# A change to a kernel

A Trainium2 kernel in raw Bass. Each change is traced through the code before it is run; then its result is given, and at the end why.

## The inputs

From the reference program:

~~~python
kernel_name = 'mk_prb_d1_jaxref_r8_84eb24'
~~~

The reference program's inputs, by name, type and shape:

~~~text
L0_attn_hidden_states: float32 [2, 1024, 256]
L0_attn_basis_q: float32 [64, 256]
L0_attn_phase_q: float32 [256, 64]
L0_attn_amp_q: float32 [256, 64]
L0_attn_basis_k: float32 [64, 256]
L0_attn_phase_k: float32 [256, 64]
L0_attn_amp_k: float32 [256, 64]
L0_attn_basis_v: float32 [64, 256]
L0_attn_phase_v: float32 [256, 64]
L0_attn_amp_v: float32 [256, 64]
L0_attn_basis_o: float32 [64, 256]
L0_attn_phase_o: float32 [256, 64]
L0_attn_amp_o: float32 [256, 64]
L0_ffn_w_norm: float32 [256]
L0_ffn_w_router: float32 [256, 32]
L0_ffn_w_gate: float32 [32, 256, 176]
L0_ffn_w_up: float32 [32, 256, 176]
L0_ffn_w_down: float32 [32, 176, 256]
L0_ffn_sw_gate: float32 [256, 704]
L0_ffn_sw_up: float32 [256, 704]
L0_ffn_sw_down: float32 [704, 256]
L0_ffn_w_shared_gate: float32 [256, 1]
~~~

## The kernel

This version passes the check below. Parts that the changes do not touch are left out, as marked.

~~~python
from contextlib import ExitStack
import concourse.bass as bass
from concourse import mybir
FP32 = mybir.dt.float32
BF16 = mybir.dt.bfloat16
U32 = mybir.dt.uint32
ALU = mybir.AluOpType
ACT = mybir.ActivationFunctionType
AX = mybir.AxisListType
P = 128
BATCH, SEQ, HID = 2, 1024, 256
TOK = BATCH * SEQ
TILES = TOK // P
HC = HID // P
HEADS, HD, HARM = 16, 16, 64
GH = 4
# ... lines 17 to 19 left out
N = 512
QH = SEQ // N
STEPS = QH * KT
EXPERTS, TOPK, FF, CAP = 32, 4, 176, 128
SLOTS = EXPERTS * CAP
# ... lines 25 to 28 left out
BLK = TOK // N
# ... lines 30 to 46 left out
def build(nc, x, bq, pq, aq, bk, pk, ak, bv, pv, av, bo, po, ao, w_norm, w_router, w_gate, w_up,
          w_down, sw_gate, sw_up, sw_down, w_sg, out):
    ctx = ExitStack()
    with ctx:
        def sb(name, shape, dt=FP32):
            return ctx.enter_context(nc.sbuf_tensor(name, shape, dt))
        def sem(name):
            return ctx.enter_context(nc.semaphore(name))
# ... lines 55 to 57 left out
        slot_x = nc.dram_tensor("slot_x", (SLOTS, HID), FP32).ap()
        slot_y = nc.dram_tensor("slot_y", (SLOTS + 1, HID), FP32).ap()
        res = sb("res", [P, TILES, HID])
        wide = sb("wide", [P, GROUPS * SEQ])
        xn = wide[:, 0:TILES * HID].rearrange("p (t h) -> p t h", t=TILES)
        xnT = wide[:, TILES * HID:2 * TILES * HID].rearrange("p (c t) -> p c t", c=HC)
        attT = wide[:, :].rearrange("p (g t) -> p g t", g=GROUPS)
        xf = sb("xf", [P, TILES, HID])
# ... lines 66 to 73 left out
        sw_dn = sb("sw_dn", [FCH[0], len(FCH), HID])
        ident = sb("ident", [P, P])
        ident_b = sb("ident_b", [P, P], BF16)
        before = sb("before", [P, P], BF16)
        ones_b = sb("ones_b", [P, P], BF16)
        bT = sb("bT", [P, 2, HC, P])
        wq = sb("wq", [P, HID])
        wk = sb("wk", [P, HID])
        wv = sb("wv", [P, HID])
        wo = sb("wo", [P, HID])
        boT = sb("boT", [P, HG, P])
        wr = sb("wr", [P, HC, EXPERTS + 1])
        rt = sb("rt", [P, 2, N])
        rvo = sb("rvo", [P, N])
        rem = sb("rem", [P, 2, N])
# ... lines 89 to 101 left out
        iota_e = sb("iota_e", [P, EXPERTS], BF16)
# ... lines 103 to 106 left out
            return probf[:, N * i:N * (i + 1)].rearrange("p (c m h) -> p c m h", c=2, m=4)
        phase, amp, turn, ang, wmat = (holo(i) for i in range(5))
        bo_pad = probf[:, 5 * N:6 * N].rearrange("p (g j d) -> p g j d", g=HG, j=GH)
        basis = probf[:, 6 * N:7 * N].rearrange("p (s h) -> p s h", s=2)
        zeros = probf[:, 7 * N:9 * N]
        wn = probf[:, 9 * N:9 * N + HID]
        parts = [(q_mem, k_mem)[i // 2][:, :].bitcast(BF16)[:, 2 * GH * SEQ + 3 * N * (i % 2):
                                                            2 * GH * SEQ + 3 * N * (i % 2 + 1)]
                 .rearrange("p (s t) -> p s t", s=3) for i in range(4)]
        v_stage = v_stack[:, 1:3, :, :, :].rearrange("p b k j d -> p b (k j d)").rearrange(
            "p b (t h d) -> p b t h d", t=2, h=HEADS)
        rm = wide[:, TILES * HID:2 * TILES * HID]
        onehot = rm[:, 0:1024].bitcast(BF16).rearrange("p (k t e) -> p k t e", k=TOPK, t=TILES)
        def routing(i):
            return rm[:, 1024 + N * i:1024 + N * (i + 1)].rearrange("p (t e) -> p t e", t=TILES)
        probs, rtmp, pos, cum0, cum1 = (routing(i) for i in range(5))
        mask_b = rm[:, 1024 + 5 * N:1024 + 5 * N + N // 2].bitcast(BF16).rearrange("p (t e) -> p t e", t=TILES)
# ... lines 124 to 138 stand in the diff
        out.append(job)
        while at < uses * (i + 1) // len(jobs):
            if at == 16 + LAG + 4:
                out.append(("bias", 0))
            out.append(("use", at))
            at += 1
    return out
JOBS = ("bases", "xT", "weights", "out_basis", "res_qk", "qk", "res_v", "v", "xfT", "logits", "count")
def attend(nc, sem, v):
    names = ("x res wide xn xnT attT xf xfT q_stack k_stack v_stack prob ident ident_b before ones_b bT wq wk wv wo "
             "boT wr rt rvo rem mx nm nmT slot wsel sgate small place bn mv top8 idx8 idxf iota_e eps psum phase amp "
             "turn ang wmat bo_pad basis zeros wn parts v_stage onehot probs rtmp pos cum0 cum1 mask_b slot_x slot_y "
             "v_wide q_parts k_parts")
    (x, res, wide, xn, xnT, attT, xf, xfT, q_stack, k_stack, v_stack, prob, ident, ident_b, before, ones_b, bT, wq, wk,
     wv, wo, boT, wr, rt, rvo, rem, mx, nm, nmT, slot, wsel, sgate, small, place, bn, mv, top8, idx8, idxf, iota_e, eps,
# ... lines 154 to 160 stand in the diff
    pool_step = sem("pool_step")
    const_ok = sem("const_ok")
    dve_step = sem("dve_step")
    pad_ok = sem("pad_ok")
    var_ok = sem("var_ok")
    sqrt_ok = sem("sqrt_ok")
    xn_ok = sem("xn_ok")
    ms_ok = sem("ms_ok")
    rms_ok = sem("rms_ok")
    xf_ok = sem("xf_ok")
    xn_free = sem("xn_free")
    ang_ok = sem("ang_ok")
    sin_ok = sem("sin_ok")
    wmat_ok = sem("wmat_ok")
    job_full = sem("job_full")
    job_free = sem("job_free")
    rem_ok = sem("rem_ok")
    mid_ok = sem("mid_ok")
    low_ok = sem("low_ok")
    low2_ok = sem("low2_ok")
    part_out = [sem(f"part_out{i}") for i in range(4)]
    v_out = [sem(f"v_out{i}") for i in range(2)]
    exp_in = sem("exp_in")
    exp_ok = sem("exp_ok")
    mask_ok = sem("mask_ok")
    stack_in = [sem(f"stack_in{i}") for i in range(3)]
    v_in = [sem(f"v_in{i}") for i in range(3)]
    ones_ok = sem("ones_ok")
    mbank_full = sem("mbank_full")
    mbank_free = sem("mbank_free")
    nm_step = sem("nm_step")
    bias_in = [sem(f"bias_in{h}") for h in range(2)]
    score_ok = sem("score_ok")
    exp_done = sem("exp_done")
    av_done = sem("av_done")
    evac_done = sem("evac_done")
# ... lines 197 to 203 stand in the diff
    J = {e: i for i, e in enumerate(jobs)}
    SBANKS = 3
    units = [("unit", 0, w) for w in range(UNITS)]
    half = UNITS // 2
    ORDER = units[:LAG] + [("turn", -1, 1)] + units[LAG:half + LAG] + [("turn", 0, 0)] + units[half + LAG:]
    START = [u for u in ORDER if u[1] == 0]
    def number(k, use):
        return MBANK * k + (use - 1)
    def stream(G, off):
        return ([(G + 1, off + 1, use) for use in range(EARLY, MBANK)] + [(G + 2, off + 2, use) for use in range(EARLY)])
    def pe_use(pe, k, mod, num, what, fill=None):
        kind, back, w = what
        bank = 2 * (num[1] % 2)
        def begin():
            if num[0] is not None:
                pe.wait_ge(mbank_free, num[0])
        def piece(kh):
# ... lines 221 to 237 left out
    def dve_use(dve, k, num, what, first=False):
        kind, back, w = what
        bank = 2 * (num[1] % 2)
        dve.wait_ge(mbank_full, num[0] + 1)
        if kind == "turn":
            if not first:
# ... lines 244 to 248 left out
        if w % half == half - 1:
# ... lines 250 to 254 left out
            dve.scalar_tensor_tensor(nm[:, h, 1, :, :], m2, -1.0, nm[:, h, 0, :, :],
                                     ALU.mult, ALU.subtract).then_inc(nm_step, 1)
    def start_use(n):
        if n < len(START):
            return 0, n, START[n]
        return 1, n, ORDER[n - len(START)]
    def load(sp, G, buf):
        for st, dram, runs in ((q_stack, q_parts, Q_RUNS), (k_stack, k_parts, K_RUNS)):
            flat = dram.rearrange("g s (d j) t -> g s d (j t)", j=GH)
            for at, lo, n in runs:
                sp.dma_start(st[HD * at:HD * (at + n), buf, :, :].rearrange("p j t -> p (j t)"),
                             flat[bass.ds(G, 1), lo:lo + n, :, :].rearrange("g s d n -> (g s d) n")).then_inc(stack_in[buf], 16)
    def load_v(sp, G, buf):
        vw = v_wide.rearrange("g (t p) n -> g p t n", p=P)
        sp.dma_start(v_stack[:, buf, :, :, :].rearrange("p t j d -> p t (j d)"),
                     vw[bass.ds(G, 1), :, :, :].rearrange("g p t n -> (g p) t n")).then_inc(v_in[buf], 16)
    def bias(sp, G, buf, h):
        use = ORDER.index(("turn", 0, 0)) if h == 0 else MBANK + ORDER.index(("turn", -1, 1))
        sp.wait_ge(mbank_free, number(G, use) + 1)
        for s in range(2):
            sp.dma_start(q_stack[SROWS + s:SROWS + s + 1, buf, 2 * h:2 * h + 2, :].rearrange("a j (t c) -> a (j t) c", t=KT),
# ... lines 276 to 281 stand in the diff
                fill = it + (mod // 3 + 1) if use == 0 else None
                uses += pe_use(pe, k, mod, (number(k, use - 1), (use + 1) % 2), ORDER[use], fill)
        pe.wait_ge(v_in[buf], 16 * (it + (off // 3 + 1)))
        for h in range(2):
            pe.wait_ge(bias_in[h], 16 * BIAS_DMAS * (G + 1))
        for s in range(STEPS):
            qh, kt = s // KT, s % KT
            for j in range(GH):
                u = GH * s + j
                if not (peel == "first" and u < SBANKS):
                    pe.wait_ge(exp_done, GH * STEPS * G + (u - SBANKS + 1))
                pe.matmul(psum[:, 4 + (off + u) % SBANKS, :], k_stack[0:KROWS, buf, j, P * kt:P * (kt + 1)],
                          q_stack[0:KROWS, buf, j, N * qh:N * (qh + 1)], start=True, stop=True).then_inc(score_ok, 1)
                if uses:
                    uses.pop(0)[1]()
                if uses and uses[0][0] == "turn":
                    uses.pop(0)[1]()
                if j == 1 and not (peel == "first" and s == 0):
                    av_step(pe, G, off, s - 1, peel)
    def av_step(pe, G, off, s, peel):
        buf = (off + s // STEPS) % 3
        qh, kt = s % STEPS // KT, s % KT
        pe.wait_ge(exp_done, GH * STEPS * G + GH * (s + 1))
        if kt == 0 and not (peel == "first" and qh == 0):
            pe.wait_ge(evac_done, QH * G + qh)
        for j in range(GH):
            last = pe.matmul(psum[32 * j:32 * (j + 1), 4 + SBANKS, :], v_stack[:, buf, kt, j, :],
                             prob[:, (off * STEPS + s) % 3, j, :], start=(kt == 0), stop=(kt == KT - 1))
        last.then_inc(av_done, 1)
    def act_group(act, G, off, it, peel):
        for s in range(STEPS):
            for j in range(GH):
                u = GH * s + j
                act.wait_ge(score_ok, GH * STEPS * G + (u + 1))
                if j == 0 and not (peel == "first" and s < 3):
                    act.wait_ge(av_done, STEPS * G + (s - 2))
                act.activation(prob[:, (off * STEPS + s) % 3, j, :], psum[:, 4 + (off + u) % SBANKS, :], ACT.Exp,
                               scale=SCALE).then_inc(exp_done, 1)
                if j == 1 and s == 0 and peel != "first":
                    evac(act, G - 1, 1)
                if j == 1 and s == KT:
                    if peel == "first":
                        act.wait_ge(xn_free, BLK)
                    if off == 1:
                        act.wait_ge(routed, 1)
                    evac(act, G, 0)
    def evac(act, G, qh):
        act.wait_ge(av_done, STEPS * G + KT * (qh + 1))
        act.copy(attT[:, bass.ds(G, 1), N * qh:N * (qh + 1)], psum[:, 4 + SBANKS:5 + SBANKS, :]).then_inc(evac_done, 1)
    def groups(eng, run):
        run(0, 0, 0, "first")
        with eng.Fori(0, (GROUPS - 2) // 3) as it:
            for off in range(1, 4):
                run(it * 3 + off, off, it, None)
        run(GROUPS - 1, (GROUPS - 1) % 3, (GROUPS - 1) // 3, "last")
    def low_wait(eng, n):
        if n < 8:
            eng.wait_ge(low_ok, n + 1)
        else:
            eng.wait_ge(low2_ok, n - 7)
    with nc.Block() as block:
        @block.sync
        def _(sp):
# ... lines 345 to 350 stand in the diff
                sp.dma_start(slot_x[N * i:N * (i + 1), :].rearrange("(p r) h -> p (r h)", p=P),
                             zeros).then_inc(zero_out, 16)
            sp.dma_start(slot_y[SLOTS:SLOTS + 1, :], zeros[0:1, 0:HID]).then_inc(zero_out, 16)
            for e in plan:
                if e[0] in ("qk", "low"):
                    n = e[1] - 1 if e[0] == "qk" else e[1]
                    if n < 0 or (e[0] == "qk" and n == 7):
                        continue
                    low_wait(sp, n)
                    b, u = n // 4, n % 4
                    dst = (q_parts, k_parts)[u // 2]
                    for i in range(2):
                        sp.dma_start(dst[HG * (b // 2) + 2 * (u % 2) + i, :, :, N * (b % 2):N * (b % 2 + 1)]
                                     .rearrange("s p t -> p s t"), parts[n % 4][64 * i:64 * (i + 1), :, :]).then_inc(part_out[n % 4], 16)
                elif e[0] == "v":
                    n = e[1]
                    sp.wait_ge(job_free, J[e] + 1)
                    for t in range(2):
                        tile = 2 * n + t
                        row = P * (tile % KT)
                        sp.dma_start(v_wide[HG * (tile // KT):HG * (tile // KT + 1), row:row + P, :].rearrange("g p n -> p g n"),
                                     v_stage[:, n % 2, t, :, :].rearrange("p (g j) d -> p g (j d)", g=HG)).then_inc(v_out[n % 2], 16)
                elif e[0] == "load":
                    if e[1] == 0:
                        for i in range(4):
                            sp.wait_ge(part_out[i], 64)
                    load(sp, e[1], e[1])
                elif e[0] == "load_v":
                    for i in range(2):
                        sp.wait_ge(v_out[i], 64)
# ... lines 381 to 386 stand in the diff
            for i in range(2):
# ... lines 388 to 394 stand in the diff
            for i, (o, n) in enumerate(zip(FOFF, FCH)):
                sp.dma_start(v["sw_dn"][0:n, i, :], v["sw_down"][o:o + n, :]).then_inc(late_in, 16)
            for h in range(2):
                bias(sp, 1, 1, h)
            with sp.Fori(0, (GROUPS - 2) // 3) as it:
                for off in range(1, 4):
                    G = it * 3 + off
                    sp.wait_ge(av_done, STEPS * G + 1)
                    load(sp, (G + 2) % GROUPS, (off + 2) % 3)
                    load_v(sp, (G + 2) % GROUPS, (off + 2) % 3)
                    for h in range(2):
                        bias(sp, G + 1, (off + 1) % 3, h)
            sp.wait_ge(late_in, 16 * 8)
            sp.wait_ge(zero_out, 16 * 9)
            sp.wait_ge(stack_in[GROUPS % 3], 16 * STACK_DMAS * (GROUPS // 3 + 1))
            sp.wait_ge(v_in[GROUPS % 3], 16 * (GROUPS // 3 + 1))
        @block.gpsimd
        def _(pool):
            count = [0]
            def link(ins):
                count[0] += 1
                ins.then_inc(pool_step, 1)
                pool.wait_ge(pool_step, count[0])
# ... lines 418 to 425 left out
                               pattern=[[1, P]], channel_multiplier=-1).then_inc(const_ok, 1)
            halves = ((wq, 64), (wk, 0), (wv, 64), (wo, 0))
            for i, (w, lo) in enumerate(halves):
                pool.wait_ge(const_ok, 4 + i)
                pool.memset(w[lo:lo + 64, :], 0.0).then_inc(const_ok, 1)
            pool.wait_ge(const_ok, 8)
            pool.memset(ones_b[:, :], 1.0).then_inc(const_ok, 1)
            pool.iota(iota_e[:, :], pattern=[[1, EXPERTS]], base=0, channel_multiplier=0,
                      allow_small_or_imprecise_dtypes=True).then_inc(const_ok, 1)
            for i in range(2):
                pool.memset(v_stage[:, i, :, :, HD:32], 1.0).then_inc(const_ok, 1)
            pool.wait_ge(const_ok, CONSTS)
            for buf in range(2):
                pool.memset(k_stack[SROWS:KROWS, buf, :, :], 1.0).then_inc(ones_ok, 1)
                pool.wait_ge(ones_ok, buf + 1)
            for b in range(BLK):
# ... lines 442 to 451 stand in the diff
                sl = slice(TPB * b, TPB * (b + 1))
                blk = [P, TPB, HID]
                count[0] += 1
                pool.tensor_tensor(xf[:, sl, :], xn[:, sl, :], small[:, 7, sl].unsqueeze(2).broadcast_to(blk),
                                   ALU.mult).then_inc(pool_step, 1)
# ... lines 457 to 465 stand in the diff
            cur, nxt, sh = cum0, cum1, 1
            while sh < TILES:
                link(pool.tensor_copy(nxt[:, 0:sh, :], cur[:, 0:sh, :]))
                link(pool.tensor_tensor(nxt[:, sh:, :], cur[:, sh:, :], cur[:, 0:TILES - sh, :], ALU.add))
                cur, nxt, sh = nxt, cur, 2 * sh
            link(pool.tensor_tensor(pos[:, 1:, :], pos[:, 1:, :], cur[:, 0:TILES - 1, :], ALU.add))
            one, two = place[:, 0, :, :], place[:, 1, :, :]
            for k in range(TOPK):
                link(pool.tensor_tensor(rtmp, onehot[:, k, :, :], pos, ALU.mult))
                n = EXPERTS // 2
                while n > 1:
                    link(pool.tensor_tensor(rtmp[:, :, 0:n], rtmp[:, :, 0:n], rtmp[:, :, n:2 * n], ALU.add))
                    n //= 2
                link(pool.tensor_tensor(one[:, k, :], rtmp[:, :, 0], rtmp[:, :, 1], ALU.add))
            link(pool.tensor_scalar(two, one, float(CAP), None, ALU.is_lt))
            link(pool.tensor_tensor(wsel[:, :, :], top8[:, :, 0:TOPK].rearrange("p t k -> p k t"), two, ALU.mult))
            ids = rtmp[:, 0:2, :].rearrange("p a e -> p (a e)").rearrange("p (k t) -> p k t", k=TOPK)
            link(pool.tensor_scalar(ids, idxf[:, :, 0:TOPK].rearrange("p t k -> p k t"), float(CAP), None, ALU.mult))
            link(pool.tensor_tensor(one, one, ids, ALU.add))
            link(pool.tensor_scalar(one, one, float(-SLOTS), None, ALU.add))
            link(pool.tensor_tensor(one, one, two, ALU.mult))
            pool.tensor_scalar(slot[:, :, :], one, float(SLOTS), None, ALU.add).then_inc(routed, 1)
            pool.wait_ge(routed, 1)
            pool.wait_ge(zero_out, 16 * 9)
            for t in range(TILES):
                for k in range(TOPK):
                    pool.indirect_dma_start(out=slot_x, out_offset=bass.IndirectOffsetOnAxis(ap=slot[:, k, t:t + 1], axis=0),
                                            in_=xf[:, t, :], in_offset=None, bounds_check=SLOTS - 1,
                                            oob_is_err=False).then_inc(scattered, 16)
# ... lines 495 to 519 stand in the diff
            late = []
            for e in plan:
                kind = e[0]
                if kind in JOBS:
                    j = J[e]
                    bank = psum[:, 4 + j % 4, :]
                    act.wait_ge(job_full, j + 1)
                if kind == "bases":
                    act.copy(bT[:, :, :, :].rearrange("p s c h -> p (s c h)"), bank).then_inc(job_free, 1)
                elif kind == "weights":
                    for w, lo in ((wq, 0), (wk, 64)):
                        act.copy(w[lo:lo + 64, :].rearrange("p (g d j) -> p g d j", g=HG, d=HD),
                                 psum[lo:lo + 64, 4 + j % 4, 0:HID].rearrange("p (g j d) -> p g d j", g=HG, j=GH))
                    act.copy(wv[0:64, :], psum[0:64, 4 + j % 4, HID:2 * HID])
                    act.copy(wo[64:128, :], psum[64:128, 4 + j % 4, HID:2 * HID]).then_inc(job_free, 1)
                elif kind == "out_basis":
                    act.copy(boT[:, :, :].rearrange("p g h -> p (g h)"), bank).then_inc(job_free, 1)
                elif kind in ("xT", "xfT"):
                    dst = (xnT if kind == "xT" else xfT)[:, e[2], N * e[1]:N * (e[1] + 1)]
                    act.copy(dst, bank).then_inc(job_free, 1)
                elif kind == "res_qk":
                    if e[1] >= 2:
                        act.wait_ge(job_full, J[("qk", 4 * (e[1] - 2) + 3)] + 1)
                    act.copy(rt[:, e[1] % 2, :], bank).then_inc(job_free, 1)
                elif kind == "res_v":
                    if e[1]:
                        act.wait_ge(job_full, J[("v", 2 * e[1] - 1)] + 1)
                    act.copy(rvo[:, :], bank).then_inc(job_free, 1)
                elif kind == "v":
# ... lines 549 to 551 left out
                        act.wait_ge(v_out[n % 2], 32 * (n // 2))
                    act.copy(v_stage[:, n % 2, :, :, 0:HD],
                             bank.rearrange("p (t h d) -> p t h d", t=2, h=HEADS)).then_inc(job_free, 1)
                elif kind == "qk":
                    if e[1] >= 4:
                        act.wait_ge(part_out[e[1] % 4], 32 * (e[1] // 4))
                    act.copy(parts[e[1] % 4][:, 0, :], bank).then_inc(job_free, 1)
                elif kind == "logits":
                    lg = bank.rearrange("p (t e) -> p t e", e=64)
                    act.copy(probs[:, 8 * e[1]:8 * (e[1] + 1), :], lg[:, :, 0:EXPERTS])
                    act.copy(small[:, 9, 8 * e[1]:8 * (e[1] + 1)], lg[:, :, EXPERTS]).then_inc(job_free, 1)
                elif kind == "count":
                    act.copy(((pos, cum0)[e[1]]).rearrange("p t e -> p (t e)"), bank).then_inc(job_free, 1)
                elif kind == "square":
                    for t in range(TILES):
                        act.wait_ge(xn_ok, t + 1)
                        act.activation(xf[:, t, :], xn[:, t, :], ACT.Square, scale=1.0 / 16.0,
# ... lines 569 to 574 stand in the diff
                    act.activation(small[:, 10, :], small[:, 9, :], ACT.Tanh, scale=0.5).then_inc(exp_ok, 1)
                if late and kind != "use":
                    middle(late.pop())
                if kind == "qk":
                    late.append(e[1])
            act.wait_ge(zero_out, 16 * 9)
            act.wait_ge(xf_ok, BLK)
            groups(act, lambda *a: act_group(act, *a))
            evac(act, GROUPS - 1, 1)
        @block.tensor
        def _(pe):
            pe.wait_ge(const_ok, 8)
            for e in plan:
                kind = e[0]
                if kind == "use":
                    k, n, what = start_use(e[1])
                    if e[1] == 0:
                        pe.wait_ge(stack_in[0], 16 * STACK_DMAS)
                        pe.wait_ge(ones_ok, 2)
                    fill = 1 if k == 1 and n == len(START) else None
                    for _, piece in pe_use(pe, k, k, (n - 1 if n >= 2 else None, n), what, fill):
                        piece()
                    continue
                if kind not in JOBS:
                    continue
                j = J[e]
                if j >= 4:
                    pe.wait_ge(job_free, j - 3)
                    if jobs[j - 4][0] == "qk":
# ... lines 604 to 610 stand in the diff
                                                basis[:, s, P * c:P * (c + 1)], ident[:, :])
                elif kind == "weights":
                    pe.wait_ge(wmat_ok, 1)
                    for s in range(2):
                        for c in range(HC):
                            last = pe.transpose(bank[:, P * (2 * s + c):P * (2 * s + c + 1)],
                                                wmat[:, c, 2 * s:2 * s + 2, :], ident[:, :])
                elif kind == "out_basis":
                    pe.wait_ge(wmat_ok, 2)
                    for g in range(HG):
                        last = pe.transpose(bank[:, P * g:P * (g + 1)], bo_pad[:, g, :, :], ident[:, :])
                elif kind in ("xT", "xfT"):
                    src = xn if kind == "xT" else xf
                    if kind == "xT":
                        pe.wait_ge(xn_ok, TPB * (e[1] + 1))
                    else:
                        pe.wait_ge(xf_ok, e[1] + 1)
                    for t in range(TPB):
                        last = pe.transpose(bank[:, P * t:P * (t + 1)],
                                            src[:, TPB * e[1] + t, P * e[2]:P * (e[2] + 1)], ident[:, :])
                elif kind in ("res_qk", "res_v"):
                    pe.wait_ge(job_free, J[("xT", e[1], 1)] + 1)
                    for c in range(HC):
                        last = pe.matmul(bank, bT[:, int(kind == "res_v"), c, :], xnT[:, c, N * e[1]:N * (e[1] + 1)],
# ... lines 635 to 645 stand in the diff
                                         wv[:, :], start=True, stop=True)
                elif kind == "logits":
                    pe.wait_ge(vec_in, 48)
                    pe.wait_ge(job_free, J[("xfT", 2 * e[1] + 1, 1)] + 1)
                    for t in range(8):
                        tt = 8 * e[1] + t
                        for c in range(HC):
                            last = pe.matmul(bank[:, 64 * t:64 * t + EXPERTS + 1], xfT[:, c, P * tt:P * (tt + 1)],
                                             wr[:, c, :], start=(c == 0), stop=(c == HC - 1))
                elif kind == "count":
                    pe.wait_ge(mask_ok, 1)
                    pe.wait_ge(const_ok, 9)
                    last = pe.matmul(bank, (before, ones_b)[e[1]][:, :], mask_b.rearrange("p t e -> p (t e)"),
# ... lines 659 to 665 stand in the diff
        def _(dve):
            steps = [0]
            def link(ins):
                steps[0] += 1
                ins.then_inc(dve_step, 1)
                dve.wait_ge(dve_step, steps[0])
            def inverse_root(var, root, e, tmp, y):
                link(dve.reciprocal(y, root))
                link(dve.tensor_tensor(tmp, y, y, ALU.mult))
                link(dve.scalar_tensor_tensor(tmp, var, e, tmp, ALU.add, ALU.mult))
                link(dve.tensor_scalar(tmp, tmp, -0.5, 1.5, ALU.mult, ALU.add))
                link(dve.tensor_tensor(y, y, tmp, ALU.mult))
            def statistics(i):
                for b in range(2 * i, 2 * i + 2):
                    dve.wait_ge(x_in[b], 16)
                    for t in range(TPB * b, TPB * (b + 1)):
                        last = dve.bn_stats(bn[:, t, :], res[:, t, :])
                link(last)
                for t in range(8 * i, 8 * (i + 1)):
                    last = dve.bn_aggr(mv[:, t, :], bn[:, t, :])
                last.then_inc(var_ok, 1)
            def normalise(i):
                sl = slice(8 * i, 8 * (i + 1))
                dve.wait_ge(sqrt_ok, i + 1)
                inverse_root(mv[:, sl, 1], small[:, 0, sl], LN_EPS, small[:, 1, sl], small[:, 2, sl])
                for t in range(8 * i, 8 * (i + 1)):
                    dve.tensor_scalar(xn[:, t, :], res[:, t, :], mv[:, t, 0:1], small[:, 2, t:t + 1],
                                      ALU.subtract, ALU.mult).then_inc(xn_ok, 1)
            dve.memset(bo_pad, 0.0)
# ... lines 695 to 701 stand in the diff
            link(dve.scalar_tensor_tensor(ang, turn, -TWO_PI_LO, ang, ALU.mult, ALU.add))
# ... lines 703 to 713 stand in the diff
                dve.tensor_tensor(parts[n % 4][:, 2, :], rem[:, n % 2, :], parts[n % 4][:, 1, :],
                                  ALU.subtract).then_inc(low_ok, 1)
            for e in plan:
                kind = e[0]
                if kind == "use":
                    k, n, what = start_use(e[1])
                    dve_use(dve, k, (n, n), what, True)
                elif kind == "qk":
                    n = e[1]
                    dve.wait_ge(job_free, J[e] + 1)
                    if n >= 10:
                        dve.wait_ge(low2_ok, n - 9)
                    elif n >= 2:
                        dve.wait_ge(low_ok, n - 1)
                    dve.tensor_tensor(rem[:, n % 2, :], psum[:, 4 + J[e] % 4, :], parts[n % 4][:, 0, :],
                                      ALU.subtract).then_inc(rem_ok, 1)
                    if 1 <= n < 8:
                        low(n - 1)
                elif e == ("low", 7):
                    low(7)
                elif kind == "rms":
# ... lines 735 to 740 left out
                elif kind == "soft1":
                    dve.wait_ge(job_free, J[("logits", 1)] + 1)
                    link(dve.tensor_reduce(small[:, 8, :], probs, AX.X, ALU.max))
                    dve.tensor_tensor(probs, probs, small[:, 8, :].unsqueeze(2).broadcast_to([P, TILES, EXPERTS]),
                                      ALU.subtract).then_inc(exp_in, 1)
                elif kind == "soft3":
# ... lines 747 to 750 left out
                    link(dve.tensor_tensor(probs, probs, small[:, 12, :].unsqueeze(2).broadcast_to([P, TILES, EXPERTS]), ALU.mult))
# ... lines 752 to 757 left out
                elif kind == "soft4":
                    dve.wait_ge(const_ok, 10)
                    link(dve.tensor_copy(idxf[:, :, :], idx8[:, :, :]))
                    ie = iota_e[:, :].unsqueeze(1).broadcast_to([P, TILES, EXPERTS])
                    for k in range(TOPK):
                        last = dve.tensor_tensor(onehot[:, k, :, :], ie,
                                                 idxf[:, :, k:k + 1].broadcast_to([P, TILES, EXPERTS]), ALU.is_equal)
# ... lines 765 to 768 left out
            def run(G, off, it, peel):
                if peel != "last":
                    for k, mod, use in stream(G, off):
                        dve_use(dve, k, (number(k, use), use + 1), ORDER[use])
            groups(dve, run)
def feed_forward(nc, sem, v):
# ... lines 775 to 808 left out
    per = HID + HC * 2 * FF + 2 * HID
    xb = [qm[:, per * i:per * i + HID] for i in range(4)]
    wgu = [qm[:, per * i + HID:per * i + HID + HC * 2 * FF].rearrange("p (c s f) -> p c s f", c=HC, s=2) for i in range(4)]
    wdn = [qm[0:FHALF, per * (i + 1) - 2 * HID:per * (i + 1)].rearrange("p (c h) -> p c h", c=2) for i in range(4)]
# ... lines 813 to 816 left out
    xbT = [take(HID).rearrange("p (c t) -> p c t", c=HC) for _ in range(2)]
    silu = [take(FF) for _ in range(2)]
    hid = [take(FF) for _ in range(2)]
    hidT = [take(2 * P)[0:FHALF, :].rearrange("p (c t) -> p c t", c=2) for _ in range(2)]
    ysb = [take(HID) for _ in range(2)]
    den = [take(SEQ) for _ in range(2)]
    rc = take(GROUPS * SEQ // 32)
    ssilu = [take(N)[0:FCH[0], :] for _ in range(2)]
    ET = EXPERTS // 4
# ... lines 826 to 830 left out
    def turns(eng, run):
        run(0, "first")
# ... lines 833 to 858 left out
    def down(pe, e, r, lap):
# ... lines 860 to 863 left out
        for c in range(2):
            last = pe.matmul(psum[:, 6 + r % 2, 0:HID], hidT[r % 2][:, c, :], wdn[r][:, c, :],
# ... lines 866 to 877 left out
    def shared_tail(pe, b):
# ... lines 879 to 885 left out
        for i in range(2):
# ... lines 887 to 889 left out
            for t in range(2):
                tt = 2 * i + t
                for f in range(NF):
                    last = pe.matmul(psum[:, 6 + i, HID * t:HID * (t + 1)],
# ... lines 894 to 900 left out
            for t in range(2):
                tt = 2 * i + t
                last = pe.matmul(psum[:, 5, HID * t:HID * (t + 1)], ro[:, P * tt:P * (tt + 1)], wo[:, :],
                                 start=True, stop=True)
            last.then_inc(att_ps, 1)
    with nc.Block() as block:
        @block.sync
        def _(sp):
# ... lines 909 to 913 left out
            def load_up(e, r):
                sp.dma_start(xb[r], xv[bass.ds(e, 1), :, :].rearrange("a p h -> (a p) h")).then_inc(up_in[r], 16)
                for s, w in enumerate((gv, uv)):
# ... lines 917 to 934 left out
            def run(it, peel):
                for r in range(4):
# ... lines 937 to 940 left out
                    if not (peel == "first" and r < 2):
# ... lines 942 to 945 left out
            store(EXPERTS - 2, 2)
            store(EXPERTS - 1, 3)
# ... lines 948 to 952 left out
        def _(pool):
# ... lines 954 to 960 left out
            for i in range(2):
                pool.wait_ge(y_out[i], 16 * EXPERTS // 2)
# ... lines 963 to 970 left out
        def _(act):
            def tokens(e, r):
                act.wait_ge(bufT_ps, e + 1)
                act.copy(xbT[r % 2].rearrange("p c t -> p (c t)"), psum[:, r % 2, 0:HID]).then_inc(bufT_ok, 1)
            def out_rows(e, r, stores):
# ... lines 976 to 978 left out
                act.copy(ysb[r % 2], psum[:, 6 + r % 2, 0:HID]).then_inc(y_ok, 1)
            def run(it, peel):
                for r in range(4):
# ... lines 982 to 986 left out
                    if not (peel == "first" and r < 2):
                        out_rows(e - 2, r, None if peel == "first" else it * 2 + (r // 2 - 1))
# ... lines 989 to 1003 left out
            out_rows(EXPERTS - 2, 0, EXPERTS // 2 - 1)
            out_rows(EXPERTS - 1, 1, EXPERTS // 2 - 1)
            for b in range(1, BLK):
                shared_silu(b)
                out_resonance(b - 1)
            out_resonance(BLK - 1)
        @block.tensor
        def _(pe):
            def run(it, peel):
                for r in range(4):
# ... lines 1014 to 1017 left out
                    if not (peel == "first" and r < 1):
                        hidden_T(pe, e - 1, (r - 1) % 4)
                    if not (peel == "first" and r < 2):
# ... lines 1021 to 1025 left out
            hidden_T(pe, EXPERTS - 1, 3)
            down(pe, EXPERTS - 2, 2, ET - 1)
            down(pe, EXPERTS - 1, 3, ET - 1)
            for b in range(1, BLK):
                shared_gate_up(pe, b)
                if b == 1:
                    pe.wait_ge(norm_ok, GROUPS)
                    pe.wait_ge(y_ok, EXPERTS)
                shared_tail(pe, b - 1)
            shared_tail(pe, BLK - 1)
        @block.vector
        def _(dve):
# ... lines 1038 to 1056 left out
            def run(it, peel):
                for r in range(4):
# ... lines 1059 to 1065 left out
                    if not (peel == "first" and r < 1):
                        hidden_out(e - 1, (r - 1) % 4, not (peel == "first" and r < 3))
            def mix(b):
                for i in range(2):
                    n = 2 * b + i
                    dve.wait_ge(sh_ps, n + 1)
                    for t in range(2):
                        tile = 2 * n + t
                        last = dve.scalar_tensor_tensor(res[:, tile, :], psum[:, 6 + i, HID * t:HID * (t + 1)],
# ... lines 1075 to 1095 left out
            hidden_out(EXPERTS - 1, 3, True)
            for b in range(1, BLK):
                shared_hidden(b)
                mix(b - 1)
            mix(BLK - 1)
# ... lines 1101 to 1105 left out
def kernel(**inputs):
# ... lines 1107 to 1116 left out
    for i, (shape, dtype) in enumerate(_OUTS):
# ... lines 1118 to 1123 left out
~~~

## The check

Each version is built for the chip and then run in the instruction-level simulator with its race detector on. The run must end, and the outputs must be finite and agree with the reference within bounds. A version can fail by a data race, a semaphore race, a deadlock, NaN or inf, wrong values, a read of memory that it has not written, or a refusal by the build. The simulator fills memory that was never written with NaN and refuses most reads of bytes that still belong to an earlier tile. The race detector takes semaphore waits and drains, with what follows from them, as order. Queue order serves between TensorE's matmuls and transposes, except in the row-tile case below; on another engine it does not order a compute instruction's write after an earlier compute instruction's read, whatever the distance. It also counts as data races, when nothing orders them, two engines on one PSUM bank and 32-partition quadrant, reads included; two matmuls from different row tiles of one tiling mode into one bank and quadrant; and two Pool instructions in which different Q7 cores both read or both write the same 16 partitions, the cores being counted from each operand's start partition. A wait on an engine's compute instruction covers its earlier compute instructions. Most reads of SBUF or PSUM bytes last written under another tensor's name are refused, padding included.

## Change 1, to the kernel above

~~~diff
--- before.py
+++ after.py
@@ -124,15 +124,15 @@
         attend(nc, sem, locals())
         feed_forward(nc, sem, locals())
 def schedule():
-    first = [("bases",), ("xT", 0, 0), ("xT", 0, 1), ("weights",), ("out_basis",), ("res_qk", 0)]
-    first += [("qk", n) for n in range(4)] + [("xT", 1, 0), ("xT", 1, 1), ("res_qk", 1)]
-    first += [("qk", n) for n in range(4, 8)] + [("low", 7), ("load", 0)]
-    first += [("res_v", 0), ("v", 0), ("v", 1), ("res_v", 1), ("v", 2), ("v", 3), ("load_v", 0)]
-    jobs = [("xT", 2, 0), ("xT", 2, 1), ("xT", 3, 0), ("xT", 3, 1), ("square",), ("load", 1), ("res_qk", 2)]
-    jobs += [("qk", n) for n in range(8, 12)] + [("res_qk", 3)] + [("qk", n) for n in range(12, 16)] + [("low", 15)]
-    jobs += [("res_v", 2), ("v", 4), ("v", 5), ("res_v", 3), ("v", 6), ("v", 7), ("rms",)]
+    first = [("bases",), ("sin",), ("xT", 0, 0), ("xT", 0, 1), ("res_qk", 0), ("res_v", 0), ("root",), ("weights",),
+             ("out_basis",), ("qk", 0), ("qk", 1), ("v", 0), ("qk", 2), ("qk", 3), ("v", 1), ("xT", 1, 0), ("xT", 1, 1),
+             ("res_qk", 1), ("res_v", 1), ("qk", 4), ("qk", 5), ("v", 2), ("qk", 6), ("qk", 7), ("v", 3), ("low", 7),
+             ("load", 0), ("square",), ("xT", 2, 0), ("xT", 2, 1), ("rms",), ("res_qk", 2), ("res_v", 2), ("load_v", 0),
+             ("xT", 3, 0), ("xT", 3, 1)]
+    jobs = [("qk", 8), ("qk", 9), ("v", 4), ("load", 1), ("qk", 10), ("qk", 11), ("v", 5), ("res_qk", 3), ("res_v", 3)]
     jobs += [("xfT", b, c) for b in range(BLK) for c in range(HC)] + [("logits", 0), ("logits", 1)]
-    jobs += [("soft1",), ("soft2",), ("soft3",), ("soft4",), ("count", 0), ("count", 1)]
+    jobs += [("soft1",), ("qk", 12), ("v", 6), ("soft2",), ("qk", 13), ("soft3",), ("qk", 14), ("v", 7), ("qk", 15),
+             ("low", 15), ("soft4",), ("count", 0), ("count", 1)]
     uses = MBANK - 1 + EARLY
     out, at = list(first), 0
     for i, job in enumerate(jobs):
@@ -154,7 +154,9 @@
      psum, phase, amp, turn, ang, wmat, bo_pad, basis, zeros, wn, parts, v_stage, onehot, probs, rtmp, pos, cum0, cum1,
      mask_b, slot_x, slot_y, v_wide, q_parts, k_parts) = (v[n] for n in names.split())
     x_in = [sem(f"x_in{i}") for i in range(BLK)]
-    holo_in = sem("holo_in")
+    phase_in = sem("phase_in")
+    amp_in = sem("amp_in")
+    basis_in = sem("basis_in")
     vec_in = sem("vec_in")
     late_in = sem("late_in")
     zero_out = sem("zero_out")
@@ -197,7 +199,6 @@
     routed = sem("routed")
     scattered = sem("scattered")
     mats = [(v["pq"], v["aq"]), (v["pk"], v["ak"]), (v["pv"], v["av"]), (v["po"], v["ao"])]
-    HOLO = 2 * len(mats) + 4
     CONSTS = 12
     plan = schedule()
     jobs = [e for e in plan if e[0] in JOBS]
@@ -276,6 +277,8 @@
                          nmT[16 * s:16 * (s + 1), h, :]).then_inc(bias_in[h], 16)
     def pe_group(pe, G, off, it, peel):
         buf = off % 3
+        if off == 2:
+            pe.wait_ge(ones_ok, 3)
         uses = []
         if peel != "last":
             for k, mod, use in stream(G, off):
@@ -345,6 +348,14 @@
             xr = x.rearrange("b s h -> (b s) h").rearrange("(t p) h -> p t h", p=P)
             for i in range(BLK):
                 sp.dma_start(res[:, TPB * i:TPB * (i + 1), :], xr[:, TPB * i:TPB * (i + 1), :]).then_inc(x_in[i], 16)
+            for m, (_, am) in enumerate(mats):
+                sp.dma_start(amp[:, :, m, :], am.rearrange("(c p) h -> p c h", p=P)).then_inc(amp_in, 16)
+            wn_src = v["w_norm"].rearrange("(a h) -> a h", a=1)
+            sp.dma_start(wn, wn_src.broadcast_to([P, HID])).then_inc(vec_in, 16)
+            sp.dma_start(wr[:, :, 0:EXPERTS], v["w_router"].rearrange("(c p) e -> p c e", p=P)).then_inc(vec_in, 16)
+            with nc.allow_non_contiguous_dma(reason="one column of 256 weights"):
+                sp.dma_start(wr[:, :, EXPERTS:EXPERTS + 1],
+                             v["w_sg"].rearrange("(c p) e -> p c e", p=P)).then_inc(vec_in, 16)
             sp.wait_ge(vec_in, 48)
             sp.wait_ge(const_ok, 1)
             for i in range(8):
@@ -381,6 +392,7 @@
                     load_v(sp, 0, 0)
                 elif e[0] == "bias":
                     bias(sp, 0, 0, e[1])
+            bias(sp, 0, 0, 1)
             for i in range(4):
                 sp.wait_ge(part_out[i], 128)
             load(sp, 2, 2)
@@ -388,7 +400,6 @@
                 sp.wait_ge(v_out[i], 128)
             load_v(sp, 1, 1)
             load_v(sp, 2, 2)
-            bias(sp, 0, 0, 1)
             sgu = v["sw_gu"]
             sp.dma_start(sgu[:, :, 0, :], v["sw_gate"].rearrange("(c p) f -> p c f", p=P)).then_inc(late_in, 16)
             sp.dma_start(sgu[:, :, 1, :], v["sw_up"].rearrange("(c p) f -> p c f", p=P)).then_inc(late_in, 16)
@@ -442,10 +453,6 @@
                 pool.wait_ge(xn_ok, TPB * (b + 1))
                 sl = slice(TPB * b, TPB * (b + 1))
                 pool.tensor_tensor(res[:, sl, :], res[:, sl, :], xn[:, sl, :], ALU.add).then_inc(xn_free, 1)
-            for n in range(8, 16):
-                pool.wait_ge(mid_ok, n + 1)
-                pool.tensor_tensor(parts[n % 4][:, 2, :], rem[:, n % 2, :], parts[n % 4][:, 1, :],
-                                   ALU.subtract).then_inc(low2_ok, 1)
             pool.wait_ge(rms_ok, 1)
             pool.wait_ge(vec_in, 48)
             for b in range(BLK):
@@ -457,9 +464,13 @@
                 pool.wait_ge(pool_step, count[0])
                 pool.tensor_tensor(xf[:, sl, :], xf[:, sl, :], wn.unsqueeze(1).broadcast_to(blk),
                                    ALU.mult).then_inc(xf_ok, 1)
+            for n in range(8, 16):
+                pool.wait_ge(mid_ok, n + 1)
+                pool.tensor_tensor(parts[n % 4][:, 2, :], rem[:, n % 2, :], parts[n % 4][:, 1, :],
+                                   ALU.subtract).then_inc(low2_ok, 1)
             for i in range(4):
                 pool.wait_ge(part_out[i], 128)
-            pool.wait_ge(xf_ok, BLK)
+            pool.wait_ge(low2_ok, 8)
             pool.memset(k_stack[SROWS:KROWS, 2, :, :], 1.0).then_inc(ones_ok, 1)
             pool.wait_ge(ones_ok, 3)
             pool.wait_ge(job_free, J[("count", 1)] + 1)
@@ -495,25 +506,15 @@
             pool.wait_ge(scattered, 16 * TOPK * TILES)
         @block.scalar
         def _(act):
-            for m, (ph, am) in enumerate(mats):
-                act.dma_start(phase[:, :, m, :], ph.rearrange("(c p) h -> p c h", p=P)).then_inc(holo_in, 16)
-                act.dma_start(amp[:, :, m, :], am.rearrange("(c p) h -> p c h", p=P)).then_inc(holo_in, 16)
-            act.dma_start(basis[0:64, 0, :], v["bq"]).then_inc(holo_in, 16)
-            act.dma_start(basis[64:128, 0, :], v["bk"]).then_inc(holo_in, 16)
-            act.dma_start(basis[0:64, 1, :], v["bv"]).then_inc(holo_in, 16)
-            act.dma_start(basis[64:128, 1, :], v["bo"]).then_inc(holo_in, 16)
-            wn_src = v["w_norm"].rearrange("(a h) -> a h", a=1)
-            act.dma_start(wn, wn_src.broadcast_to([P, HID])).then_inc(vec_in, 16)
-            act.dma_start(wr[:, :, 0:EXPERTS], v["w_router"].rearrange("(c p) e -> p c e", p=P)).then_inc(vec_in, 16)
-            with nc.allow_non_contiguous_dma(reason="one column of 256 weights"):
-                act.dma_start(wr[:, :, EXPERTS:EXPERTS + 1],
-                              v["w_sg"].rearrange("(c p) e -> p c e", p=P)).then_inc(vec_in, 16)
-            for i in range(2):
+            for m, (ph, _) in enumerate(mats):
+                act.dma_start(phase[:, :, m, :], ph.rearrange("(c p) h -> p c h", p=P)).then_inc(phase_in, 16)
+            for i, w in enumerate(("bq", "bk", "bv", "bo")):
+                act.dma_start(basis[64 * (i % 2):64 * (i % 2 + 1), i // 2, :], v[w]).then_inc(basis_in, 16)
+            def root(i):
                 act.wait_ge(var_ok, i + 1)
                 act.activation(small[:, 0, 8 * i:8 * (i + 1)], mv[:, 8 * i:8 * (i + 1), 1], ACT.Sqrt,
                                bias=eps[:, 0:1]).then_inc(sqrt_ok, 1)
-            act.wait_ge(ang_ok, 1)
-            act.activation(wmat, ang, ACT.Sin).then_inc(sin_ok, 1)
+            root(0)
             def middle(n):
                 act.wait_ge(rem_ok, n + 1)
                 act.copy(parts[n % 4][:, 1, :], rem[:, n % 2, :]).then_inc(mid_ok, 1)
@@ -569,6 +570,11 @@
                                        accum_out=small[:, 4, t:t + 1]).then_inc(ms_ok, 1)
                     act.wait_ge(ms_ok, TILES)
                     act.activation(small[:, 5, :], small[:, 4, :], ACT.Sqrt, bias=eps[:, 1:2]).then_inc(sqrt_ok, 1)
+                elif kind == "sin":
+                    act.wait_ge(ang_ok, 1)
+                    act.activation(wmat, ang, ACT.Sin).then_inc(sin_ok, 1)
+                elif kind == "root":
+                    root(1)
                 elif kind == "soft2":
                     act.wait_ge(exp_in, 1)
                     act.activation(probs, probs, ACT.Exp).then_inc(exp_ok, 1)
@@ -604,7 +610,7 @@
                         pe.wait_ge(rem_ok, jobs[j - 4][1] + 1)
                 bank = psum[:, 4 + j % 4, :]
                 if kind == "bases":
-                    pe.wait_ge(holo_in, 16 * HOLO)
+                    pe.wait_ge(basis_in, 16 * 4)
                     for s in range(2):
                         for c in range(HC):
                             last = pe.transpose(bank[:, P * (2 * s + c):P * (2 * s + c + 1)],
@@ -635,11 +641,11 @@
                                          start=(c == 0), stop=(c == HC - 1))
                 elif kind == "qk":
                     b, u = e[1] // 4, e[1] % 4
-                    pe.wait_ge(job_free, J[("res_qk", b)] + 1)
+                    pe.wait_ge(job_free, max(J[("res_qk", b)], J[("weights",)]) + 1)
                     last = pe.matmul(bank, (wq, wk)[u // 2][:, P * (u % 2):P * (u % 2 + 1)], rt[:, b % 2, :],
                                      start=True, stop=True)
                 elif kind == "v":
-                    pe.wait_ge(job_free, J[("res_v", e[1] // 2)] + 1)
+                    pe.wait_ge(job_free, max(J[("res_v", e[1] // 2)], J[("weights",)]) + 1)
                     for t in range(2):
                         tt = 2 * (e[1] % 2) + t
                         last = pe.matmul(bank[:, HID * t:HID * (t + 1)], rvo[:, P * tt:P * (tt + 1)],
@@ -659,7 +665,6 @@
                                      start=True, stop=True)
                 last.then_inc(job_full, 1)
             pe.wait_ge(job_free, len(jobs))
-            pe.wait_ge(ones_ok, 3)
             groups(pe, lambda *a: pe_group(pe, *a))
             av_step(pe, GROUPS - 1, (GROUPS - 1) % 3, STEPS - 1, "last")
         @block.vector
@@ -695,7 +700,7 @@
             dve.memset(eps[:, 0:1], LN_EPS)
             link(dve.memset(eps[:, 1:2], RMS_EPS))
             statistics(0)
-            dve.wait_ge(holo_in, 16 * HOLO)
+            dve.wait_ge(phase_in, 16 * 4)
             link(dve.tensor_scalar(turn, phase, INV_TWO_PI, 0.25, ALU.mult, ALU.add))
             link(dve.tensor_scalar(turn, turn, ROUND, ROUND, ALU.add, ALU.subtract))
             link(dve.scalar_tensor_tensor(ang, turn, -TWO_PI_HI, phase, ALU.mult, ALU.add))
@@ -703,11 +708,13 @@
             link(dve.tensor_scalar(ang, ang, PI / 2, PI, ALU.add, ALU.min))
             dve.tensor_scalar(ang, ang, -PI, None, ALU.max).then_inc(ang_ok, 1)
             normalise(0)
-            statistics(1)
+            dve.wait_ge(amp_in, 16 * 4)
             dve.wait_ge(sin_ok, 1)
             dve.tensor_tensor(wmat, wmat, amp, ALU.mult).then_inc(wmat_ok, 1)
+            dve.wait_ge(basis_in, 16 * 4)
             dve.tensor_copy(bo_pad[64:128, :, :, 0:HD],
                             basis[64:128, 1, :].rearrange("p (g j d) -> p g j d", g=HG, j=GH)).then_inc(wmat_ok, 1)
+            statistics(1)
             normalise(1)
             def low(n):
                 dve.wait_ge(mid_ok, n + 1)
~~~

### Trace

Step 1, hunks in order.
- `schedule()`: new event order. "sin" and "root" become events, v jobs are interleaved with qk jobs, and qk 12 to 15 fall after the logits.
- Semaphores: `holo_in` becomes `phase_in`, `amp_in`, `basis_in`; `HOLO` goes.
- `pe_group`: `ones_ok` 3 is awaited where `off == 2`; the wait before `groups` goes.
- SP: amp, wn and wr loads move to it. `bias(sp, 0, 0, 1)` moves ahead of `load(sp, 2, 2)`.
- Pool: the eight `low2_ok` subtractions move behind the xf products. The `k_stack` buffer 2 memset waits `low2_ok` 8 instead of `xf_ok` BLK.
- ACT: keeps phase and basis loads; `root(0)` before the plan, `root(1)` and Sin inside it.
- PE: `basis_in` wait; qk and v wait the later of their res job and "weights".
- DVE: split waits; `statistics(1)` now follows the wmat and bo_pad work.

Step 2, start-up cycle. Can ACT and DVE block each other before the plan? DVE runs `statistics(0)`, needs `phase_in` 64, increments `ang_ok`, then `normalise(0)` waits `sqrt_ok` 1, which `root(0)` gives after `var_ok` 1. ACT then takes "bases" (PE needs only `const_ok` 8 and `basis_in` 64) and "sin" (`ang_ok` was already set). DVE's `sin_ok` wait is met. Then wmat, bo_pad and `statistics(1)` give `var_ok` 2. ACT reaches "root" after xT 0 and the res jobs of block 0, which need `xn_ok` 4 from `normalise(0)` only. `root(1)` gives `sqrt_ok` 2 for `normalise(1)`. No cycle.

Step 3, split DMA counts. Phase has four DMAs, amp four, basis four; each wait is 64, the full sum. vec_in keeps three, waited at 48. The wmat product waits `amp_in` and `sin_ok`; the bo_pad copy and the "bases" transposes each wait `basis_in`. Every reader has its own full-count wait, and no wait uses a partial count.

Step 4, PSUM banks of jobs. Indices: bases 0, xT 1 and 2, res_qk 3, res_v 4, weights 5, out_basis 6, qk0 7, qk1 8, v0 9, qk2 10, qk3 11, v1 12. Job 11 reuses qk0's bank: `pe.wait_ge(job_free, j - 3)` plus `rem_ok` 1 order ACT's and DVE's reads first. Job 12 reuses qk1's and waits `rem_ok` 2.

At the tail the order is qk13, qk14, v7, qk15, count0, count1. Count0 waits `rem_ok` 14 and count1 waits `rem_ok` 15. qk15's bank is reused by no job. Can an attention score overwrite it while DVE still reads it for rem 15? `job_free, len(jobs)` covers ACT, and through the `rem_ok` 16 that `middle(15)` waits for before the count copies it covers DVE's read too. Both count jobs also have `pe.wait_ge(mask_ok, 1)`, and the mask comes from onehot, which DVE writes in soft4, after qk15 in DVE's order. The incrementing line falls in the left-out 765 to 768. PE matmuls read `mask_b`, so its producer must follow onehot, hence `soft4`; a wait on it covers rem 15 earlier on DVE.

Step 5, rt and rvo reuse. res_v 1 overwrites rvo after `job_full` of v1, res_v 2 after v3, res_v 3 after v5; in the new list each of those v jobs precedes that res_v. res_qk 2 overwrites rt[0] after qk3, res_qk 3 overwrites rt[1] after qk7. qk 8 to 11 read rt[0] and 12 to 15 rt[1]. No wait looks ahead.

Weights are now after res_qk 0, so a qk waiting only for res_qk 0 would read wq early. `max(J[("res_qk", b)], J[("weights",)]) + 1` and the same in v close that.

Step 6, routing aliases. `rm` is the xnT memory, and qk/v jobs now run after probs are written. Do they read xnT? They read rt and rvo. The xnT readers, res_qk 3 and res_v 3, stand before the xfT jobs and logits, and ACT writes probs only after `job_full` of the logits, which PE reaches later. Disjoint in time.

Step 7, rem, mid, low chain. First trips: ACT runs `middle(0)` at event qk1 and `middle(1)` at v0. DVE at qk1 writes rem[1], then `low(0)` waits `mid_ok` 1; at qk2 it waits `low_ok` 1 before overwriting rem[0]. Middle trip: qk7 is followed by v3, where `middle(7)` runs, so ("low", 7) is satisfied. Upper half: DVE at qk10 waits `low2_ok` 1; Pool needs `mid_ok` 9, and `middle(8)` runs at event qk9. Last: `middle(13)` pops at soft3, waiting `rem_ok` 14, set by DVE at qk13 before its own soft3; `middle(14)` pops at v7, `middle(15)` at ("low", 15). All waits point backwards in the plan.

Step 8, Pool's new order. Pool now blocks on `rms_ok` before low 8. "square" and "rms" are in the first list, before qk8, and need only `xn_ok` 16 and `sqrt_ok` 3. Then xf needs `vec_in`. No qk8 dependence, so Pool arrives. xfT waits `xf_ok`, produced even before low 8.

Step 9, SP stores against ACT. qk12 needs `part_out[0]` 96: low 8, stored at event qk9. qk15 needs low 11, stored at event qk12. SP can stall in `bias` of h = 0 until `mbank_free` for the turn use, issued about four uses earlier in the plan; that use needs only earlier events. v2 waits v0's store, v4 waits v2's; both precede. `load` 0 waits four `part_out` 64 after ("low", 7), the last store.

Step 10, moved bias h = 1. Its wait is on a use that must already lie in the plan, since group 0 awaits `bias_in` before its own stream. k = 1 uses need `stack_in[1]`, and `load` 1 is in the plan. So SP waits for nothing that its later loads must supply.

Step 11, buffer 2 ones. Does anything read k_stack rows SROWS:KROWS of buffer 2 before `off == 2`? The main matmul uses `0:KROWS` with `buf = off % 3`, first 2 at off 2, after the new wait. Buffers 0 and 1 are covered by `ones_ok` 2 at use 0. Groups 0 and 1 run `stream` units on buffer 2, with operand rows left out (221 to 237). Those units compute the maxima that become the bias rows, and group 0's run before any bias is written, so including those rows would already read unwritten memory. They can only use the rows below, loaded under `stack_in`.

The memset overwrites parts bytes: `part_out` 128 on all four implies the stores, hence low2, mid and rem reads are done. Its rows do not meet those of `load(sp, 2, 2)`.

Step 12, DVE reorder. `statistics(1)` uses its own tiles of bn and mv and links between stats and aggregation; Pool adds into res only after `xn_ok` of that block. The bo_pad memset precedes several linked waits, so the copy over it is ordered.

Step 13, weighing. No fault was found. The riskiest new access is the score matmul into qk15's bank, closed by `pe.wait_ge(mask_ok, 1)`; next is the buffer 2 ones read, closed by `pe.wait_ge(ones_ok, 3)` at `off == 2`. The remaining doubt lies in left-out lines. The forecast is a pass.

Verdict before the run: it passes the check (chance of passing: 88 in 100).

### Result

The version passed the check.

## Why change 1 passed

A near version read memory that it had not written, or went out of bounds:

~~~text
RuntimeError: Attempt to read data for sbuf tensor wq (id: 21) accessed memory that's partially uninitialized
~~~

From that version to this one:

~~~diff
--- before.py
+++ after.py
@@ -642,9 +642,9 @@
                 elif kind == "qk":
                     b, u = e[1] // 4, e[1] % 4
-                    pe.wait_ge(job_free, J[("res_qk", b)] + 1)
+                    pe.wait_ge(job_free, max(J[("res_qk", b)], J[("weights",)]) + 1)
                     last = pe.matmul(bank, (wq, wk)[u // 2][:, P * (u % 2):P * (u % 2 + 1)], rt[:, b % 2, :],
                                      start=True, stop=True)
                 elif kind == "v":
-                    pe.wait_ge(job_free, J[("res_v", e[1] // 2)] + 1)
+                    pe.wait_ge(job_free, max(J[("res_v", e[1] // 2)], J[("weights",)]) + 1)
                     for t in range(2):
                         tt = 2 * (e[1] % 2) + t
~~~

The riskiest line is the PE wait for the first "qk" job. `schedule()` now puts ("res_qk", 0) at job 3 and ("weights",) at job 5, with ("qk", 0) at job 7. For job 7 the bank rule waits `job_free` 4, and `J[("res_qk", 0)] + 1` is also 4. Neither reaches 6, the count that ACT gives after copying the weights.

The added `max(J[("res_qk", b)], J[("weights",)]) + 1` makes the wait 6, and the "v" jobs get the same. In the kernel before, "weights" was job 3 and ("res_qk", 0) job 5, so waiting for 6 covered the weights too.

The near version lacks only these two `max` terms. There PE could read `wq` before ACT's `act.copy(w[lo:lo + 64, :]...` wrote partitions 0 to 63. Pool's memset had filled 64 to 127 only, which fits the message's "partially uninitialized" for `wq`. The reading instruction is not named; a "qk" matmul is likely, since those matmuls use `wq`.

The deciding rule comes from the code and the architecture page of the Trainium skill: engines run in parallel and only semaphores order them, so PE must wait for the count that follows the write.

The trace in hindsight. Step 5 decided it: "a qk waiting only for res_qk 0 would read wq early", closed by the `max` lines; the near version's message confirms it. Step 13 ranked the score matmul into the last "qk" bank as riskiest, but the near run shows a failure only for the weights wait. Steps 4, 8, 9, 10 and 11 lean on left-out lines: the `mask_ok` increment, the "rms" body, `LAG`, `MBANK` and `EARLY`, and the operand rows of the maxima units. The pass settles those doubts for the simulator; the chip was not run.

To carry over. When a job list is reordered and waits are counts taken from job positions, recompute for each consumer whether its count still covers every producer, including one that used to be covered only because it stood earlier in the list.
